# A change to a kernel

A Trainium2 kernel in raw Bass. Each change is traced through the code before it is run; then its result is given, and at the end why.

## The inputs

From the reference program:

~~~python
kernel_name = 'mk_conv_preact_d2_conv_nhwc32_3b29c3'
_drawn_inputs = setup_inputs
def setup_inputs(seed: int = 0):
    np.random.seed(seed)
    _w = jnp.asarray
    def _rec_inputs():
        import jax
        import jax.numpy as jnp
        _gk = jax.random.key(seed)
        x = -7.109e-05 + 0.9999 * jax.random.normal(jax.random.fold_in(_gk, 1), (8, 512, 512, 32), jnp.float32)
        return x
    x = _rec_inputs()
    def _L0_conv_setup():
        import jax, jax.numpy as jnp
        import numpy as np
        B, H, Wd, C = (8, 512, 512, 32)
        MODES = 32
        key = jax.random.key(seed)
        k1, k2 = jax.random.split(key)
        x = jax.random.normal(k1, (B, H, Wd, C), dtype=jnp.float32)
        scale = (2.0 / (C + C)) ** 0.5
        W = jax.random.normal(k2, (MODES, MODES, C, C), dtype=jnp.float32) * scale
        return {'x': x, 'W': W}
    _L0_conv_all = _L0_conv_setup()
    _L0_conv_in = {k: v for k, v in _L0_conv_all.items() if k in ('W', )}
    del _L0_conv_all
    def _L1_conv_setup():
        import jax, jax.numpy as jnp
        import numpy as np
        from jax import lax
        K = 5
        PAD = K - 1
        PAD_L = PAD // 2
        PAD_R = PAD - PAD_L
        def _mvcnn_down(inputs, w, b):
            kernel = jnp.transpose(w[:, :, 0, :], (1, 0, 2))
            def conv_row(x):
                return lax.conv_general_dilated(x, kernel, window_strides=(1,), padding=[(PAD_L, PAD_R)], dimension_numbers=('NWC', 'WIO', 'NWC'))
            rows = jnp.transpose(inputs, (1, 0, 2, 3))
            def step(carry, row):
                x = row + carry
                r = jax.nn.relu(conv_row(x) + b)
                return (r, r)
            init = jnp.zeros_like(rows[0])
            _, out_rows = lax.scan(step, init, rows)
            return jnp.transpose(out_rows, (1, 0, 2, 3))
        key = jax.random.key(seed)
        k1, k2 = jax.random.split(key)
        B, H, W, C = (16, 256, 256, 32)
        inputs = jax.random.normal(k1, (B, H, W, C), dtype=jnp.float32)
        w = jax.random.normal(k2, (C, K, 1, C), dtype=jnp.float32) * 0.05
        b = jnp.zeros((C,), dtype=jnp.float32)
        return {'inputs': inputs, 'w': w, 'b': b}
    _L1_conv_all = _L1_conv_setup()
    _L1_conv_in = {k: v for k, v in _L1_conv_all.items() if k in ('w', 'b', )}
    del _L1_conv_all
    return {
        "x": x,
        "L0_conv_W": _L0_conv_in["W"],
        "L1_conv_w": _L1_conv_in["w"],
        "L1_conv_b": _L1_conv_in["b"],
    }
def setup_inputs(seed=0):
    import zlib
    import numpy as np
    out = dict(_drawn_inputs(seed))
    spreads = {'L1_conv_b': (0.0, 0.1)}
    factors = {}
    for name, (base, spread) in spreads.items():
        noise = np.random.default_rng([zlib.crc32(name.encode()), seed]).standard_normal(out[name].shape)
        drawn = base * np.exp(spread * noise) if base else spread * noise
        out[name] = jnp.asarray(drawn.astype(out[name].dtype))
    for name, factor in factors.items():
        out[name] = (out[name] * factor).astype(out[name].dtype)
    return out
~~~

## The kernel

This version passes the check below. Parts that the changes do not touch are left out, as marked.

~~~python
from contextlib import ExitStack
import concourse.bass as bass
import numpy as np
from concourse import mybir
F32 = mybir.dt.float32
F32R = mybir.dt.float32r
ALU = mybir.AluOpType
ACT = mybir.ActivationFunctionType
AX = mybir.AxisListType
P = 128
BANK = 512
M = 32
GN_EPS = 1e-5
def table_layout(H):
    sizes = [("dft_h", H // P * 64), ("dft_w", 2 * 4 * 64), ("idft_h", H), ("idft_w", 4 * P),
             ("ident", P), ("ones", P), ("dc", P), ("cross", P), ("power", P), ("power0", P),
             ("same_group16", 16), ("same_group32", 32)]
    at, cols = 0, {}
    for name, n in sizes:
        cols[name] = (at, n)
        at += n
    return cols, at
def tables(H, W):
    cols, total = table_layout(H)
    out = np.zeros((P, total))
    def put(name, rows, values):
        at, n = cols[name]
        out[rows, at:at + n] = values.reshape(values.shape[0], n)
# ... lines 29 to 37 left out
    N = H * W
# ... lines 39 to 51 left out
    put("cross", rows, np.tile(2 * twice / N, 2)[:, None] * wide)
    put("power", rows, np.tile(np.where(k == 0, 0.5, 2.0) / N, 2)[:, None] * wide)
# ... lines 54 to 60 left out
def conv_preact_pair(nc, x, spec_w, conv_w, conv_b, tab, out):
    B, H, W, C = x.shape
    assert (B, W, C) == (8, 512, 32) and H % P == 0
    HH = H // P
    G = 2
    BG = B // G
    ROW = W * C
    TW = 32
    TILES = W // 2 // TW
    TILE = 2 * TW * C
    SQ_ACT = 10
    SQ_DVE = 16 - SQ_ACT
    CH = 4
    CHUNKS = H // CH
    V_DVE = C // 4
    V_ACT = C - V_DVE
    V_PART = B * CH * C // 4
    STEPS = 16
    N2 = float(2 * H * W)
    x_tiles = x.rearrange("b (hh p) (half i w) c -> b i hh p half (w c)", p=P, half=2, i=TILES)
    x_rows = x.rearrange("b h (j q) c -> b j h (q c)", q=4)
    out_rows = out.rearrange("b h (j q) c -> b j h (q c)", q=4)
    X_dram = nc.dram_tensor("modes_in", (B, 64, C, M), F32, kind="Internal").ap()
    O_dram = nc.dram_tensor("modes_out", (2 * B, M, M, C), F32, kind="Internal").ap()
    V_dram = nc.dram_tensor("row_spectra", (CHUNKS, 64, B, CH * C), F32, kind="Internal").ap()
    ctx = ExitStack()
    with ctx:
        def sb(name, cols):
            return ctx.enter_context(nc.sbuf_tensor(name, [P, cols], F32))
        def sem(name):
            return ctx.enter_context(nc.semaphore(name))
        cols, total = table_layout(H)
        T = sb("tables", total)
        def table(name, lo=0, hi=P):
            at, n = cols[name]
            return T[lo:hi, at:at + n]
        KB = 256
        arena = sb("arena", 164 * KB)
        def region(kb, size_kb):
            return arena[:, kb * KB:(kb + size_kb) * KB]
        tile = [region(32 * s, 8 * HH).rearrange("p (hh n) -> p hh n", hh=HH) for s in range(2)]
        Z = region(64, 32).rearrange("p (c w) -> p c w", c=C)
        ZT = region(96, 16).rearrange("p (c k) -> p c k", c=C)
        X = region(128, 32).rearrange("p (b n) -> p b n", b=B)
        sq = sb("sq", B * TILES * 16)
        SQ = TILE * HH // 16
# ... lines 107 to 110 left out
        XC = region(112, 16).rearrange("p (r n) -> p r n", r=2 * B)
        O = region(96, 32).rearrange("p (b n) -> p b n", b=B)
        LV = [region(64 + 16 * s, 16).rearrange("p (m d) -> p m d", d=C) for s in range(2)]
        VH = H // 2
        VS = [region(32 * s, H // 16).rearrange("p (h d) -> p h d", d=C) for s in range(2)]
# ... lines 116 to 119 left out
        Vc = [region(128 + 4 * s, 4) for s in range(2)]
# ... lines 121 to 123 left out
        V_parts = [ctx.enter_context(nc.sbuf_tensor(f"V_parts{s}", [P, G * BANK], F32R)) for s in range(2)]
        W_parts = [ctx.enter_context(nc.sbuf_tensor(f"W_parts{s}", [P, 4 * P], F32R)) for s in range(2)]
        conv = sb("conv_w", 4 * 64).rearrange("p (m n) -> p m n", m=4)
        bias, neg_bias = sb("bias", 1), sb("neg_bias", 1)
        small = sb("small", 16 * B).rearrange("p (n b) -> p n b", b=B)
# ... lines 129 to 131 left out
        ps = [ctx.enter_context(nc.psum_tensor(f"ps{i}", [P, BANK], F32)) for i in range(8)]
# ... lines 133 to 137 left out
        rowdft_done, z_copied = sem("rowdft_done"), sem("z_copied")
        zt_done, zt_copied = sem("zt_done"), sem("zt_copied")
        coldft_done, x_copied, x_stored = sem("coldft_done"), sem("x_copied"), sem("x_stored")
        xc_in, xc_scaled = sem("xc_in"), sem("xc_scaled")
        dve_step, sums_ready, sums_done = sem("dve_step"), sem("sums_ready"), sem("sums_done")
        var_ready, root_done = sem("var_ready"), sem("root_done")
        mix_done, o_copied, o_stored = sem("mix_done"), sem("o_copied"), sem("o_stored")
        o_in, lv_zero, lv_signed = sem("o_in"), sem("lv_zero"), sem("lv_signed")
        lv_in = [sem(f"lv_in{s}") for s in range(2)]
        v_done, v_copied_act, v_copied_dve = sem("v_done"), sem("v_copied_act"), sem("v_copied_dve")
        v_stored = [sem(f"v_stored{s}") for s in range(2)]
        norm1_ready = sem("norm1_ready")
        xin_in = [sem(f"xin_in{s}") for s in range(2)]
        vc_in = [sem(f"vc_in{s}") for s in range(2)]
        w_high, w_low, v_high, v_low = sem("w_high"), sem("w_low"), sem("v_high"), sem("v_low")
        y_done, x1_done, t_done, gx_done = sem("y_done"), sem("x1_done"), sem("t_done"), sem("gx_done")
        u_done, conv_done, r_done, rt_done = sem("u_done"), sem("conv_done"), sem("r_done"), sem("rt_done")
        out_done = sem("out_done")
        stored = [sem(f"stored{s}") for s in range(4)]
        def wait(eng, s, value):
            if not isinstance(value, int) or value > 0:
                eng.wait_ge(s, value)
        XT_USE = 16 * HH
        block = ctx.enter_context(nc.Block())
        @block.sync
        def _(sp):
            sp.dma_start(T[:, :], tab).then_inc(tables_in, 16)
            def load_tiles(b, first):
                for i in range(TILES):
                    if not (first and i < 2):
                        sp.wait_ge(squared, 2 * TILES * b + 2 * (i - 1))
                        sp.wait_ge(z_copied, 2 * TILES * b + 2 * (i - 1))
                    for hh in range(HH):
                        dst = tile[i % 2][:, hh, :].rearrange("p (half n) -> p half n", half=2)
                        src = x_tiles[b, i, hh] if first else x_tiles[bass.ds(b, 1), i, hh, :, :, :][0]
                        sp.dma_start(dst, src).then_inc(tile_in[i % 2], 16)
            load_tiles(0, True)
            with sp.Fori(1, B) as b:
                load_tiles(b, False)
            sp.wait_ge(squared, 2 * (B * TILES - 1))
            sp.wait_ge(z_copied, 2 * (B * TILES - 1))
            for k in range(8):
                for q in range(4):
                    src = spec_w[:, 8 * q + k].rearrange("kx c d -> c kx d")
                    sp.dma_start(spec[32 * q:32 * q + 32, k * 1024:(k + 1) * 1024]
                                 .rearrange("c (kx d) -> c kx d", d=C), src).then_inc(spec_in[k], 16)
            for part in range(2):
                sp.wait_ge(o_copied, 8 * (part + 1))
                for q in range(4):
                    at = 8 * q + 4 * part
                    sp.dma_start(O_dram[:, at:at + 4].rearrange("r k m d -> r (k m d)"),
                                 O_part[32 * q:32 * q + 16, 4096 * part:4096 * (part + 1)]).then_inc(o_stored, 16)
            sp.wait_ge(o_stored, 128)
            sp.wait_ge(lv_zero, 1)
            def load_pair(i):
                for s in range(2):
                    b = 2 * i + s
                    src = O_dram[2 * b:2 * b + 2].rearrange("ri ky kx d -> ri kx ky d")
                    for part in range(2):
                        for ri in range(2):
                            rows = 64 * s + 32 * part
                            m = 64 * s + 32 * (ri ^ part)
                            sp.dma_start(LV[i % 2][rows:rows + 32, m:m + 32, :], src[ri]).then_inc(lv_in[i % 2], 16)
            load_pair(0)
            for ri in range(2):
                sp.dma_start(O[32 * ri:32 * ri + 32],
                             O_dram.rearrange("(b ri) ky kx d -> ri ky b (kx d)", ri=2)[ri]).then_inc(o_in, 16)
            load_pair(1)
            for n in range(8):
                i, half = n // 2, n % 2
                sp.wait_ge(v_copied_act, V_ACT * (n + 1))
                sp.wait_ge(v_copied_dve, V_DVE * (n + 1))
                for s in range(2):
                    dst = V_dram[VH // CH * half:VH // CH * (half + 1), :, 2 * i + s].rearrange("n k m -> k n m")
                    sp.dma_start(dst, VS[n % 2][64 * s:64 * s + 64].rearrange("k (n h) d -> k n (h d)", h=CH)
                                 ).then_inc(v_stored[n % 2], 16)
                if half and i < 2:
                    load_pair(i + 2)
            def load_spectra(c, slot):
                wait(sp, v_low, 4 * (c - 1))
                sp.wait_ge(sums_ready, 2)
                for part in range(2):
                    src = V_dram[bass.ds(c, 1)][0].rearrange("k b m -> k (b m)")
                    sp.dma_start(Vc[slot % 2][64 * part:64 * part + 64, :], src).then_inc(vc_in[slot % 2], 16)
            def load_rows(c, slot):
                wait(sp, x1_done, 8 * c - 8)
                sp.wait_ge(v_copied_act, V_ACT * 8)
                for b in range(B):
                    sp.dma_start(x_in[slot % 2][:, b], x_rows[b, :, bass.ds(CH * c, CH), :]
                                 ).then_inc(xin_in[slot % 2], 16)
            def store_chunk(c, c_slot):
                sp.wait_ge(out_done, 8 * c + 8)
                sp.wait_ge(norm1_ready, 1)
                for b in range(B):
                    sp.dma_start(out_rows[b, :, bass.ds(CH * c, CH), :], x1[c_slot][:, b]
                                 ).then_inc(stored[c_slot], 16)
            load_rows(0, 0)
            for s in range(2):
                sp.wait_ge(v_stored[s], 4 * 32)
            load_spectra(0, 0)
            load_spectra(1, 1)
            load_rows(1, 1)
            for c in range(2, 4):
                load_spectra(c, c)
                load_rows(c, c)
# ... lines 243 to 258 left out
        def _(pool):
            nc.gpsimd.memset(conv[:, :, :], 0.0).then_inc(conv_zero, 1)
            pool.wait_ge(conv_zero, 1)
            n = 0
            for m, (shift, first) in enumerate(((-4, 0), (0, 0), (0, 2), (4, 2))):
                for i in range(4):
                    for o in range(first, first + 2):
                        tap = i + shift - o + 2
                        if 0 <= tap < 5:
                            pool.dma_start(conv[32 * i:32 * i + 32, m, 32 * (o % 2):32 * (o % 2) + 32],
                                           conv_w[:, tap, 0, :]).then_inc(conv_in, 16)
                            n += 1
            assert n == 20
            for i in range(4):
                pool.dma_start(bias[32 * i:32 * i + 32, :], conv_b.rearrange("(c n) -> c n", n=1)).then_inc(bias_in, 16)
            def turn_modes(b):
                pool.wait_ge(x_copied, 2 * b + 2)
                pool.dma_start(X_dram[bass.ds(b, 1)].rearrange("b k c m -> k b (c m)"),
                               X[0:64, bass.ds(b, 1), :]).then_inc(x_stored, 16)
                pool.wait_ge(x_stored, 16 * b + 16)
                for q in range(4):
                    for ri in range(2):
                        src = X_dram[bass.ds(b, 1), 32 * ri + 8 * q:32 * ri + 8 * q + 8][0]
                        dst = XC[32 * q:32 * q + 32, bass.ds(2 * b + ri, 1), :].rearrange("c r (k m) -> c (r k) m", k=8)
                        pool.dma_start(dst, src.rearrange("k c m -> c k m")).then_inc(xc_in, 16)
            with pool.Fori(0, B) as b:
                turn_modes(b)
            pool.wait_ge(coldft_done, 4 * B)
            for s in range(2):
                nc.gpsimd.memset(LV[s][0:64, 64:128, :], 0.0)
                last = nc.gpsimd.memset(LV[s][64:128, 0:64, :], 0.0)
            last.then_inc(lv_zero, 1)
        @block.tensor
        def _(pe):
            pe.wait_ge(tables_in, 16)
            dft_h = table("dft_h").rearrange("p (hh k) -> p hh k", hh=HH)
            dft_w = table("dft_w").rearrange("p (s w k) -> p s w k", s=2, w=4)
            ident = table("ident")
            def row_dft(b, i):
                pe.wait_ge(tile_in[i % 2], XT_USE * (TILES // 2 * b + i // 2 + 1))
                for blk in range(2):
                    n = 2 * TILES * b + 2 * i + blk
                    wait(pe, z_copied, n - 3)
                    for hh in range(HH):
                        for half in range(2):
                            at = half * TW * C + blk * BANK
                            last = nc.tensor.matmul(ps[(2 * i + blk) % 4][64 * half:64 * half + 64, :],
                                                    dft_h[:, hh, :], tile[i % 2][:, hh, at:at + BANK],
                                                    start=(hh == 0), stop=(hh == HH - 1))
                    last.then_inc(rowdft_done, 1)
            def transpose_z(b, sub, m):
                if m == 0:
                    pe.wait_ge(z_copied, 16 * b + 8 * sub + 8)
                wait(pe, zt_copied, 16 * b + 8 * sub + m - 1)
                for c in range(4):
                    last = nc.tensor.transpose(ps[4 + m % 2][:, P * c:P * (c + 1)],
                                               Z[:, 4 * m + c, P * sub:P * (sub + 1)], ident)
                last.then_inc(zt_done, 1)
            def column_dft(b, sub, e):
                pe.wait_ge(zt_copied, 16 * b + 8 * sub + 4 * e + 4)
                if sub == 0:
                    wait(pe, x_copied, 2 * b + e - 1)
                for k in range(4):
                    half, cs = k // 2, k % 2
                    at = 64 * half + 32 * cs
                    last = nc.tensor.matmul(ps[6 + e][0:64, :], dft_w[:, cs, 2 * half + sub, :],
                                            ZT[:, 16 * e:16 * e + 16, at:at + 32],
                                            start=(sub == 0 and k == 0), stop=(sub == 1 and k == 3))
                last.then_inc(coldft_done, 1)
            def behind(b, i, first):
                if first and i < 4:
                    return
                if i == 0:
                    column_dft(b - 1, 0, 1)
                if i == 4 and not first:
                    column_dft(b - 1, 1, 1)
                prev, sub = (b - 1, 1) if i < 4 else (b, 0)
                for m in (2 * (i % 4), 2 * (i % 4) + 1):
                    transpose_z(prev, sub, m)
                if i % 4 == 2:
                    column_dft(prev, sub, 0)
            def forward(b, first):
                for i in range(TILES):
                    row_dft(b, i)
                    behind(b, i, first)
# ... lines 344 to 365 left out
                                                start=True, stop=True)
                last.then_inc(mix_done, 1)
            idft_h = table("idft_h")
            n = 0
            for i in range(4):
                pe.wait_ge(lv_signed, i + 1)
                for half in range(2):
                    for d in range(C):
                        if n % 4 == 3:
                            wait(pe, v_copied_dve, n // 4)
                        else:
                            wait(pe, v_copied_act, 3 * (n // 4 - 1) + n % 4 + 1)
                        nc.tensor.matmul(ps[n % 4][:, 0:VH], LV[i % 2][:, :, d],
                                         idft_h[:, VH * half:VH * (half + 1)],
                                         start=True, stop=True).then_inc(v_done, 1)
                        n += 1
            pe.wait_ge(sums_ready, 2)
            nc.tensor.matmul(ps[4][:, 0:C * B], table("cross", 0, 64), R1[0:64, :], start=True, stop=False)
            nc.tensor.matmul(ps[4][:, 0:C * B], table("power", 0, 64), R2[0:64, :], start=False, stop=False)
            nc.tensor.matmul(ps[4][:, 0:C * B], table("power0", 0, 64), R3[0:64, :], start=False, stop=True)
            nc.tensor.matmul(ps[5][:, 0:C * B], table("dc", 0, 64),
                             O[0:64, :, 0:C], start=True, stop=True).then_inc(sums_done, 1)
            def column_idft(n, c, slot, q, g):
                if q == 0 and g == 0:
                    pe.wait_ge(v_low, 4 * (c + 1))
                wait(pe, x1_done, 2 * (n - 1) + g + 1)
                for part in range(2):
                    last = nc.tensor.matmul(ps[g][:, :], W_parts[part][:, P * q:P * (q + 1)],
                                            V_parts[slot % 2][:, BANK * g:BANK * (g + 1)],
                                            start=(part == 0), stop=(part == 1))
                last.then_inc(y_done, 1)
            def transpose_x1(n, slot, q, k):
                wait(pe, gx_done, 2 * (n - 1) + k + 1)
                for h in range(CH):
                    last = nc.tensor.transpose(ps[2 + k][:, P * h:P * (h + 1)], x1[slot][:, 2 * q + k, h, :], ident)
                last.then_inc(t_done, 1)
            def convolve(t, g):
                pe.wait_ge(u_done, 2 * t + g + 1)
                wait(pe, r_done, 2 * (t - 1) + g + 1)
                bank = ps[4 + g]
                for m, shift in ((0, 0), (2, 1), (1, 1), (3, 2)):
                    half = m // 2
                    last = nc.tensor.matmul(bank[64 * half:64 * half + 64, :], conv[:, m, :],
                                            u[g][:, :, shift:shift + P], start=(m % 2 == 0) if half == 0 else (m == 2),
                                            stop=(m % 2 == 1))
                last.then_inc(conv_done, 1)
            def transpose_r(t, t_slot, g):
                pe.wait_ge(r_done, 2 * t + g + 1)
                wait(pe, out_done, 2 * (t - 1) + g + 1)
                for b in range(BG):
                    last = nc.tensor.transpose(ps[6 + g][:, P * b:P * (b + 1)],
                                               r[g][t_slot % 2][:, P * b:P * (b + 1)], ident)
                last.then_inc(rt_done, 1)
            def prep_t(n, s):
                slot, q = s // 4, s % 4
                if q == 0:
                    pe.wait_ge(x1_done, 2 * n + 8)
                for k in range(2):
                    transpose_x1(n, slot % 4, q, k)
            pe.wait_ge(w_low, 1)
            for n in range(9):
                for g in range(G):
                    column_idft(n, n // 4, n // 4, n % 4, g)
            for n in range(5):
                prep_t(n, n)
            def steps(it):
                known = isinstance(it, int)
                for s in range(STEPS):
                    t = STEPS * it + s
                    slot, q = (s + 9) // 4, (s + 9) % 4
                    for g in range(G):
                        convolve(t, g)
                        if g == 1:
                            transpose_r(t, s, 0)
                        elif not (known and t == 0):
                            transpose_r(t - 1, s - 1, 1)
                        if not (known and t + 9 >= H):
                            column_idft(t + 9, 4 * it + slot, slot, q, g)
                    if not (known and t + 5 >= H):
                        prep_t(t + 5, s + 5)
# ... lines 446 to 452 left out
        def _(act):
# ... lines 454 to 476 left out
            def evac(s, e):
                act.wait_ge(mix_done, e + s + 1)
                for q in range(4):
                    dst = O_part[32 * q:32 * q + 16, bass.ds(BANK * (e + s), BANK)]
                    last = nc.scalar.activation(dst, ps[4 * s + q][32 * q:32 * q + 16, :], ACT.Copy)
                last.then_inc(o_copied, 1)
            with act.Fori(0, 8) as it:
                for s in range(2):
                    evac(s, 2 * it)
            for n in range(8):
                if n >= 2:
                    act.wait_ge(v_stored[n % 2], 32 * (n // 2))
                for d in range(C):
                    if d % 4 == 3:
                        continue
                    act.wait_ge(v_done, C * n + d + 1)
                    nc.scalar.activation(VS[n % 2][:, :, d], ps[d % 4][:, 0:VH], ACT.Copy).then_inc(v_copied_act, 1)
            act.wait_ge(var_ready, 2)
            nc.scalar.activation(small[:, 9, :], small[:, 8, :], ACT.Sqrt).then_inc(root_done, 1)
            def relu(t, t_slot, g):
                if isinstance(t, int) and t == H - 1:
                    act.wait_ge(conv_done, 2 * t + g + 1)
                else:
                    act.wait_ge(u_done, 2 * t + g + 3)
                wait(act, rt_done, 2 * (t - 2) + g + 1)
                nc.scalar.activation(r[g][t_slot % 2], ps[4 + g][:, :], ACT.Relu, bias=bias[:, 0:1]).then_inc(r_done, 1)
            def normalise(n, s):
                slot, q = s // 4, s % 4
                if q == 0:
                    wait(act, u_done, 2 * n - 8)
                for k in range(2):
                    b = 2 * q + k
                    act.wait_ge(t_done, 2 * n + k + 1)
                    nc.scalar.activation(gx[slot % 2][:, b], ps[2 + k][:, :].rearrange("p (h j) -> p h j", h=CH),
                                         ACT.Identity, scale=small[:, 11, b:b + 1],
                                         bias=small[:, 13, b:b + 1]).then_inc(gx_done, 1)
            def spectra_high(c, slot, k):
                if k == 0:
                    wait(act, y_done, 8 * c - 8)
                    act.wait_ge(vc_in[slot % 2], 32 * (slot // 2 + 1) + 16 * (c - slot))
                part = slice(V_PART * k, V_PART * (k + 1))
                nc.scalar.activation(V_parts[slot % 2][:, part], Vc[slot % 2][:, part], ACT.Copy).then_inc(v_high, 1)
            act.wait_ge(norm1_ready, 1)
            act.wait_ge(bias_in, 64)
            for c in range(3):
                for k in range(4):
                    spectra_high(c, c, k)
            spectra_high(3, 3, 0)
            for n in range(5):
                normalise(n, n)
            def steps(it):
                known = isinstance(it, int)
                for s in range(STEPS):
                    t = STEPS * it + s
                    relu(t, s, 0)
                    relu(t, s, 1)
                    if not (known and t + 5 >= H):
                        normalise(t + 5, s + 5)
                    slot, k = (s + 13) // 4, (s + 13) % 4
                    if not (known and 4 * it + slot >= CHUNKS):
                        spectra_high(4 * it + slot, slot, k)
# ... lines 538 to 542 left out
        def _(dve):
            chain = [0]
            def link(ins):
                chain[0] += 1
                ins.then_inc(dve_step, 1)
                dve.wait_ge(dve_step, chain[0])
# ... lines 549 to 552 left out
            def copy_zt(b, sub, m):
                dve.wait_ge(zt_done, 16 * b + 8 * sub + m + 1)
                wait(dve, coldft_done, 4 * b + 2 * sub + m // 4 - 1)
                nc.vector.tensor_copy(ZT[:, 4 * m:4 * m + 4, :],
                                      ps[4 + m % 2][:, :].rearrange("p (c k) -> p c k", c=4)).then_inc(zt_copied, 1)
            def copy_modes(b, e):
                dve.wait_ge(coldft_done, 4 * b + e + 3)
                dst = X[0:64, bass.ds(b, 1), BANK * e:BANK * (e + 1)].rearrange("p b n -> p (b n)")
                nc.vector.tensor_copy(dst, ps[6 + e][0:64, :]).then_inc(x_copied, 1)
            def behind(b, i, first):
                if first and i < 4:
                    return
                prev, sub = (b - 1, 1) if i < 4 else (b, 0)
                for m in (2 * (i % 4), 2 * (i % 4) + 1):
                    copy_zt(prev, sub, m)
                if not first and i in (3, 5):
                    copy_modes(b - 1, (i - 3) // 2)
# ... lines 570 to 602 left out
            def group_sum(dst, bank, n, mask):
                v = masked[:, 0:B * n].rearrange("p (b g) -> p b g", b=B)
                m = table(mask).rearrange("p (b g) -> p b g", b=1).broadcast_to([P, B, n])
                link(nc.vector.tensor_tensor(v, bank[:, 0:B * n].rearrange("p (b g) -> p b g", b=B), m, ALU.mult))
                link(nc.vector.tensor_reduce(dst, v, AX.X, ALU.add))
            def variance(total, total_sq, mean, var, tmp):
                link(nc.vector.tensor_scalar(mean, total, 1.0 / N2, None, ALU.mult))
                link(nc.vector.tensor_tensor(tmp, mean, mean, ALU.mult))
                link(nc.vector.scalar_tensor_tensor(var, total_sq, 1.0 / N2, tmp, ALU.mult, ALU.subtract))
                nc.vector.tensor_scalar(var, var, 0.0, GN_EPS, ALU.max, ALU.add).then_inc(var_ready, 1)
            def reciprocal_root(var, root, tmp, dst):
                link(nc.vector.reciprocal(tmp, root))
                link(nc.vector.tensor_tensor(tmp, tmp, var, ALU.mult))
                link(nc.vector.tensor_tensor(tmp, tmp, root, ALU.add))
                link(nc.vector.tensor_scalar(tmp, tmp, 0.5, None, ALU.mult))
                link(nc.vector.reciprocal(dst, tmp))
            group_sum(small[:, 0, :], ps[0], 16, "same_group16")
            group_sum(small[:, 1, :], ps[1], 32, "same_group32")
            variance(small[:, 1, :], small[:, 0, :], small[:, 5, :], small[:, 2, :], small[:, 4, :])
            dve.wait_ge(root_done, 1)
            reciprocal_root(small[:, 2, :], small[:, 3, :], small[:, 4, :], small[:, 6, :])
            dve.wait_ge(xc_in, 16 * 8 * B)
            zero_mode = XC[0:32, :, 0].rearrange("p (b ri) -> p b ri", ri=2)[:, :, 0]
            link(nc.vector.scalar_tensor_tensor(zero_mode, small[0:32, 1, :], -0.5, zero_mode, ALU.mult, ALU.add))
            for b in range(B):
                ins = nc.vector.tensor_scalar(XC[:, 2 * b:2 * b + 2, :], XC[:, 2 * b:2 * b + 2, :],
                                              small[:, 6, b:b + 1], None, ALU.mult)
            ins.then_inc(xc_scaled, 1)
            def sign_pair(i):
                dve.wait_ge(lv_in[i % 2], 128 * (i // 2 + 1))
                for s in range(2):
                    v = LV[i % 2][64 * s + 32:64 * s + 64, 64 * s:64 * s + 32, :]
                    ins = nc.vector.tensor_scalar(v, v, -1.0, None, ALU.mult)
                ins.then_inc(lv_signed, 1)
            def image_sums(b, step):
                pr = prod[0:64, 0:C * M].rearrange("p (c m) -> p c m", m=M)
                o_t = O[0:64, b].rearrange("p (m c) -> p c m", c=C)
                cs = slice(C * b, C * (b + 1))
                if step == 0:
                    return nc.vector.tensor_tensor(pr, X[0:64, b].rearrange("p (c m) -> p c m", m=M), o_t, ALU.mult)
                if step == 1:
                    return nc.vector.tensor_reduce(R1[0:64, cs], pr, AX.X, ALU.add)
                if step == 2:
                    return nc.vector.tensor_tensor(pr, o_t, o_t, ALU.mult)
                nc.vector.tensor_copy(R3[0:64, cs], pr[:, :, 0])
                return nc.vector.tensor_reduce(R2[0:64, cs], pr, AX.X, ALU.add)
            sign_pair(0)
            sign_pair(1)
            dve.wait_ge(o_in, 32)
            for m in range(8):
                if m in (3, 5):
                    sign_pair(m // 2 + 1)
                if m >= 2:
                    dve.wait_ge(v_stored[m % 2], 32 * (m // 2))
                for d in range(3, C, 4):
                    dve.wait_ge(v_done, C * m + d + 1)
                    nc.vector.tensor_copy(VS[m % 2][:, :, d], ps[3][:, 0:VH]).then_inc(v_copied_dve, 1)
                    if d % 8 == 7:
                        ins = image_sums(m, d // 8)
                        if m < 7 or d < C - 1:
                            link(ins)
            ins.then_inc(sums_ready, 1)
            dve.wait_ge(sums_done, 2)
            group_sum(small[:, 7, :], ps[4], 32, "same_group32")
            link(nc.vector.tensor_tensor(small[:, 7, :], small[:, 7, :], small[:, 0, :], ALU.add))
            group_sum(small[:, 10, :], ps[5], 32, "same_group32")
            link(nc.vector.tensor_tensor(small[:, 10, :], small[:, 10, :], small[:, 1, :], ALU.add))
            variance(small[:, 10, :], small[:, 7, :], small[:, 12, :], small[:, 8, :], small[:, 4, :])
            dve.wait_ge(root_done, 2)
            reciprocal_root(small[:, 8, :], small[:, 9, :], small[:, 4, :], small[:, 11, :])
            link(nc.vector.tensor_tensor(small[:, 13, :], small[:, 12, :], small[:, 11, :], ALU.mult))
            link(nc.vector.tensor_scalar(small[:, 13, :], small[:, 13, :], -1.0, bias[:, 0:1], ALU.mult, ALU.add))
            for g in range(G):
                nc.vector.memset(u[g][:, :, 0:1], 0.0)
                ins = nc.vector.memset(u[g][:, :, 129:130], 0.0)
            ins.then_inc(norm1_ready, 1)
            def spectra_low(c, slot, k):
                dve.wait_ge(v_high, 4 * c + k + 1)
                part = slice(V_PART * k, V_PART * (k + 1))
                low = V_parts[slot % 2][64:128, part]
                nc.vector.tensor_tensor(low, Vc[slot % 2][64:128, part], low.bitcast(F32), ALU.subtract).then_inc(v_low, 1)
            def add_y(n, s, it, g):
                slot, q = s // 4, s % 4
                if q == 0 and g == 0:
                    dve.wait_ge(xin_in[slot % 2], 128 * (slot // 2 + 1) + 256 * it)
                    wait(dve, stored[slot % 4], 128 * (slot // 4) + 128 * it)
                dve.wait_ge(y_done, 2 * n + g + 1)
                src = x_in[slot % 2][:, BG * g:BG * (g + 1), :, C * q:C * (q + 1)]
                dst = x1[slot % 4][:, BG * g:BG * (g + 1), :, C * q:C * (q + 1)]
                y = ps[g][:, :].rearrange("p (b h c) -> p b h c", b=BG, h=CH)
                nc.vector.tensor_tensor(dst, y, src, ALU.add).then_inc(x1_done, 1)
            def next_u(t, s, g):
                slot, row = (s + 1) // 4, (s + 1) % 4
                dve.wait_ge(conv_done, 2 * t + g + 1)
                if row == 0:
                    dve.wait_ge(gx_done, 2 * (t + 1) + 4 * g + 4)
                nc.vector.scalar_tensor_tensor(
                    u[g][:, :, 1:129], ps[4 + g][:, :].rearrange("p (b j) -> p b j", b=BG), neg_bias[:, 0:1],
                    gx[slot % 2][:, BG * g:BG * (g + 1), row, :], ALU.max, ALU.add).then_inc(u_done, 1)
            def add_r(t, s, g):
                dve.wait_ge(rt_done, 2 * t + g + 1)
                v = x1[s // 4 % 4][:, BG * g:BG * (g + 1), s % 4, :]
                nc.vector.tensor_tensor(v, ps[6 + g][:, :].rearrange("p (b n) -> p b n", b=BG), v,
                                        ALU.add).then_inc(out_done, 1)
            for n in range(9):
                if n % 4 == 0:
                    for k in range(4):
                        spectra_low(n // 4, n // 4, k)
                for g in range(G):
                    add_y(n, n, 0, g)
            spectra_low(3, 3, 0)
# ... lines 714 to 717 left out
            def steps(it):
                known = isinstance(it, int)
                for s in range(STEPS):
                    t = STEPS * it + s
                    for g in range(G):
                        if not (known and t + 1 >= H):
                            next_u(t, s, g)
                        if g == 1:
                            add_r(t, s, 0)
                        elif not (known and t == 0):
                            add_r(t - 1, s + STEPS - 1, 1)
                        if not (known and t + 9 >= H):
                            add_y(t + 9, s + 9, it, g)
                    slot, k = (s + 13) // 4, (s + 13) % 4
                    if not (known and 4 * it + slot >= CHUNKS):
                        spectra_low(4 * it + slot, slot, k)
# ... lines 734 to 738 left out
_INS = ["x", "L0_conv_W", "L1_conv_w", "L1_conv_b"]
def kernel(**inputs):
# ... lines 741 to 748 left out
    for name, a in named + [("tables", tables(shape[1], shape[2]))]:
        arrays[f"in_{name}_dram"] = a
        args.append(nc.dram_tensor(f"in_{name}_dram", a.shape, _mybir.dt.from_np(a.dtype), kind="ExternalInput").ap())
    args.append(nc.dram_tensor("out_0_dram", shape, _mybir.dt.float32, kind="ExternalOutput").ap())
# ... lines 753 to 756 left out
~~~

## The check

Each version is built for the chip and then run in the instruction-level simulator with its race detector on. The run must end, and the outputs must be finite and agree with the reference within bounds. A version can fail by a data race, a semaphore race, a deadlock, NaN or inf, wrong values, a read of memory that it has not written, or a refusal by the build. The simulator fills memory that was never written with NaN and refuses most reads of bytes that still belong to an earlier tile.

## Change 1, to the kernel above

~~~diff
--- before.py
+++ after.py
@@ -76,6 +76,7 @@
     V_ACT = C - V_DVE
     V_PART = B * CH * C // 4
     STEPS = 16
+    SPECTRA = [(0, 0), (0, 1), (1, 0), (1, 1), (2, 0), (3, 0), (2, 1), (3, 1)]
     N2 = float(2 * H * W)
     x_tiles = x.rearrange("b (hh p) (half i w) c -> b i hh p half (w c)", p=P, half=2, i=TILES)
     x_rows = x.rearrange("b h (j q) c -> b j h (q c)", q=4)
@@ -158,6 +159,16 @@
             if not isinstance(value, int) or value > 0:
                 eng.wait_ge(s, value)
         XT_USE = 16 * HH
+        def turn_modes(eng, b):
+            eng.wait_ge(x_copied, 2 * b + 2)
+            eng.dma_start(X_dram[bass.ds(b, 1)].rearrange("b k c m -> k b (c m)"),
+                          X[0:64, bass.ds(b, 1), :]).then_inc(x_stored, 16)
+            eng.wait_ge(x_stored, 16 * b + 16)
+            for q in range(4):
+                for ri in range(2):
+                    src = X_dram[bass.ds(b, 1), 32 * ri + 8 * q:32 * ri + 8 * q + 8][0]
+                    dst = XC[32 * q:32 * q + 32, bass.ds(2 * b + ri, 1), :].rearrange("c r (k m) -> c (r k) m", k=8)
+                    eng.dma_start(dst, src.rearrange("k c m -> c k m")).then_inc(xc_in, 16)
         block = ctx.enter_context(nc.Block())
         @block.sync
         def _(sp):
@@ -181,6 +192,7 @@
                     src = spec_w[:, 8 * q + k].rearrange("kx c d -> c kx d")
                     sp.dma_start(spec[32 * q:32 * q + 32, k * 1024:(k + 1) * 1024]
                                  .rearrange("c (kx d) -> c kx d", d=C), src).then_inc(spec_in[k], 16)
+            turn_modes(sp, B - 1)
             for part in range(2):
                 sp.wait_ge(o_copied, 8 * (part + 1))
                 for q in range(4):
@@ -203,16 +215,18 @@
                 sp.dma_start(O[32 * ri:32 * ri + 32],
                              O_dram.rearrange("(b ri) ky kx d -> ri ky b (kx d)", ri=2)[ri]).then_inc(o_in, 16)
             load_pair(1)
-            for n in range(8):
-                i, half = n // 2, n % 2
+            def store_row_spectra(n):
+                i, half = SPECTRA[n]
                 sp.wait_ge(v_copied_act, V_ACT * (n + 1))
                 sp.wait_ge(v_copied_dve, V_DVE * (n + 1))
                 for s in range(2):
                     dst = V_dram[VH // CH * half:VH // CH * (half + 1), :, 2 * i + s].rearrange("n k m -> k n m")
                     sp.dma_start(dst, VS[n % 2][64 * s:64 * s + 64].rearrange("k (n h) d -> k n (h d)", h=CH)
                                  ).then_inc(v_stored[n % 2], 16)
-                if half and i < 2:
-                    load_pair(i + 2)
+            for n in range(6):
+                store_row_spectra(n)
+                if n in (1, 3):
+                    load_pair(n // 2 + 2)
             def load_spectra(c, slot):
                 wait(sp, v_low, 4 * (c - 1))
                 sp.wait_ge(sums_ready, 2)
@@ -221,7 +235,6 @@
                     sp.dma_start(Vc[slot % 2][64 * part:64 * part + 64, :], src).then_inc(vc_in[slot % 2], 16)
             def load_rows(c, slot):
                 wait(sp, x1_done, 8 * c - 8)
-                sp.wait_ge(v_copied_act, V_ACT * 8)
                 for b in range(B):
                     sp.dma_start(x_in[slot % 2][:, b], x_rows[b, :, bass.ds(CH * c, CH), :]
                                  ).then_inc(xin_in[slot % 2], 16)
@@ -231,12 +244,16 @@
                 for b in range(B):
                     sp.dma_start(out_rows[b, :, bass.ds(CH * c, CH), :], x1[c_slot][:, b]
                                  ).then_inc(stored[c_slot], 16)
+            for s in range(2):
+                sp.wait_ge(v_stored[s], 3 * 32)
+            load_spectra(0, 0)
+            load_spectra(1, 1)
+            store_row_spectra(6)
             load_rows(0, 0)
+            store_row_spectra(7)
+            load_rows(1, 1)
             for s in range(2):
                 sp.wait_ge(v_stored[s], 4 * 32)
-            load_spectra(0, 0)
-            load_spectra(1, 1)
-            load_rows(1, 1)
             for c in range(2, 4):
                 load_spectra(c, c)
                 load_rows(c, c)
@@ -271,18 +288,8 @@
             assert n == 20
             for i in range(4):
                 pool.dma_start(bias[32 * i:32 * i + 32, :], conv_b.rearrange("(c n) -> c n", n=1)).then_inc(bias_in, 16)
-            def turn_modes(b):
-                pool.wait_ge(x_copied, 2 * b + 2)
-                pool.dma_start(X_dram[bass.ds(b, 1)].rearrange("b k c m -> k b (c m)"),
-                               X[0:64, bass.ds(b, 1), :]).then_inc(x_stored, 16)
-                pool.wait_ge(x_stored, 16 * b + 16)
-                for q in range(4):
-                    for ri in range(2):
-                        src = X_dram[bass.ds(b, 1), 32 * ri + 8 * q:32 * ri + 8 * q + 8][0]
-                        dst = XC[32 * q:32 * q + 32, bass.ds(2 * b + ri, 1), :].rearrange("c r (k m) -> c (r k) m", k=8)
-                        pool.dma_start(dst, src.rearrange("k c m -> c k m")).then_inc(xc_in, 16)
-            with pool.Fori(0, B) as b:
-                turn_modes(b)
+            with pool.Fori(0, B - 1) as b:
+                turn_modes(pool, b)
             pool.wait_ge(coldft_done, 4 * B)
             for s in range(2):
                 nc.gpsimd.memset(LV[s][0:64, 64:128, :], 0.0)
@@ -366,25 +373,28 @@
                                                 start=True, stop=True)
                 last.then_inc(mix_done, 1)
             idft_h = table("idft_h")
-            n = 0
-            for i in range(4):
+            def row_idft(step):
+                i, half = SPECTRA[step]
                 pe.wait_ge(lv_signed, i + 1)
-                for half in range(2):
-                    for d in range(C):
-                        if n % 4 == 3:
-                            wait(pe, v_copied_dve, n // 4)
-                        else:
-                            wait(pe, v_copied_act, 3 * (n // 4 - 1) + n % 4 + 1)
-                        nc.tensor.matmul(ps[n % 4][:, 0:VH], LV[i % 2][:, :, d],
-                                         idft_h[:, VH * half:VH * (half + 1)],
-                                         start=True, stop=True).then_inc(v_done, 1)
-                        n += 1
+                for d in range(C):
+                    n = C * step + d
+                    if n % 4 == 3:
+                        wait(pe, v_copied_dve, n // 4)
+                    else:
+                        wait(pe, v_copied_act, 3 * (n // 4 - 1) + n % 4 + 1)
+                    nc.tensor.matmul(ps[n % 4][:, 0:VH], LV[i % 2][:, :, d],
+                                     idft_h[:, VH * half:VH * (half + 1)],
+                                     start=True, stop=True).then_inc(v_done, 1)
+            for step in range(5):
+                row_idft(step)
             pe.wait_ge(sums_ready, 2)
             nc.tensor.matmul(ps[4][:, 0:C * B], table("cross", 0, 64), R1[0:64, :], start=True, stop=False)
             nc.tensor.matmul(ps[4][:, 0:C * B], table("power", 0, 64), R2[0:64, :], start=False, stop=False)
             nc.tensor.matmul(ps[4][:, 0:C * B], table("power0", 0, 64), R3[0:64, :], start=False, stop=True)
             nc.tensor.matmul(ps[5][:, 0:C * B], table("dc", 0, 64),
                              O[0:64, :, 0:C], start=True, stop=True).then_inc(sums_done, 1)
+            for step in range(5, 8):
+                row_idft(step)
             def column_idft(n, c, slot, q, g):
                 if q == 0 and g == 0:
                     pe.wait_ge(v_low, 4 * (c + 1))
@@ -426,8 +436,8 @@
             for n in range(9):
                 for g in range(G):
                     column_idft(n, n // 4, n // 4, n % 4, g)
-            for n in range(5):
-                prep_t(n, n)
+                if n >= 4:
+                    prep_t(n - 4, n - 4)
             def steps(it):
                 known = isinstance(it, int)
                 for s in range(STEPS):
@@ -483,16 +493,27 @@
             with act.Fori(0, 8) as it:
                 for s in range(2):
                     evac(s, 2 * it)
+            def spectra_high(c, slot, k):
+                if k == 0:
+                    wait(act, y_done, 8 * c - 8)
+                    act.wait_ge(vc_in[slot % 2], 32 * (slot // 2 + 1) + 16 * (c - slot))
+                part = slice(V_PART * k, V_PART * (k + 1))
+                nc.scalar.activation(V_parts[slot % 2][:, part], Vc[slot % 2][:, part], ACT.Copy).then_inc(v_high, 1)
             for n in range(8):
                 if n >= 2:
                     act.wait_ge(v_stored[n % 2], 32 * (n // 2))
+                if n == 7:
+                    for c in range(2):
+                        for k in range(4):
+                            spectra_high(c, c, k)
                 for d in range(C):
+                    if n == 6 and d == C // 2:
+                        act.wait_ge(var_ready, 2)
+                        nc.scalar.activation(small[:, 9, :], small[:, 8, :], ACT.Sqrt).then_inc(root_done, 1)
                     if d % 4 == 3:
                         continue
                     act.wait_ge(v_done, C * n + d + 1)
                     nc.scalar.activation(VS[n % 2][:, :, d], ps[d % 4][:, 0:VH], ACT.Copy).then_inc(v_copied_act, 1)
-            act.wait_ge(var_ready, 2)
-            nc.scalar.activation(small[:, 9, :], small[:, 8, :], ACT.Sqrt).then_inc(root_done, 1)
             def relu(t, t_slot, g):
                 if isinstance(t, int) and t == H - 1:
                     act.wait_ge(conv_done, 2 * t + g + 1)
@@ -510,19 +531,13 @@
                     nc.scalar.activation(gx[slot % 2][:, b], ps[2 + k][:, :].rearrange("p (h j) -> p h j", h=CH),
                                          ACT.Identity, scale=small[:, 11, b:b + 1],
                                          bias=small[:, 13, b:b + 1]).then_inc(gx_done, 1)
-            def spectra_high(c, slot, k):
-                if k == 0:
-                    wait(act, y_done, 8 * c - 8)
-                    act.wait_ge(vc_in[slot % 2], 32 * (slot // 2 + 1) + 16 * (c - slot))
-                part = slice(V_PART * k, V_PART * (k + 1))
-                nc.scalar.activation(V_parts[slot % 2][:, part], Vc[slot % 2][:, part], ACT.Copy).then_inc(v_high, 1)
             act.wait_ge(norm1_ready, 1)
             act.wait_ge(bias_in, 64)
-            for c in range(3):
-                for k in range(4):
-                    spectra_high(c, c, k)
-            spectra_high(3, 3, 0)
+            for k in range(4):
+                spectra_high(2, 2, k)
             for n in range(5):
+                if n == 3:
+                    spectra_high(3, 3, 0)
                 normalise(n, n)
             def steps(it):
                 known = isinstance(it, int)
@@ -649,25 +664,32 @@
             sign_pair(0)
             sign_pair(1)
             dve.wait_ge(o_in, 32)
-            for m in range(8):
-                if m in (3, 5):
-                    sign_pair(m // 2 + 1)
+            def copy_row_spectra(m, sums):
                 if m >= 2:
                     dve.wait_ge(v_stored[m % 2], 32 * (m // 2))
                 for d in range(3, C, 4):
                     dve.wait_ge(v_done, C * m + d + 1)
                     nc.vector.tensor_copy(VS[m % 2][:, :, d], ps[3][:, 0:VH]).then_inc(v_copied_dve, 1)
-                    if d % 8 == 7:
-                        ins = image_sums(m, d // 8)
-                        if m < 7 or d < C - 1:
+                    if sums:
+                        ins = image_sums(2 * m + d // 16, d // 4 % 4)
+                        if m == 3 and d == C - 1:
+                            ins.then_inc(sums_ready, 1)
+                        else:
                             link(ins)
-            ins.then_inc(sums_ready, 1)
+            for m in range(4):
+                if m == 3:
+                    sign_pair(2)
+                copy_row_spectra(m, True)
+            copy_row_spectra(4, False)
+            sign_pair(3)
+            copy_row_spectra(5, False)
             dve.wait_ge(sums_done, 2)
             group_sum(small[:, 7, :], ps[4], 32, "same_group32")
             link(nc.vector.tensor_tensor(small[:, 7, :], small[:, 7, :], small[:, 0, :], ALU.add))
             group_sum(small[:, 10, :], ps[5], 32, "same_group32")
             link(nc.vector.tensor_tensor(small[:, 10, :], small[:, 10, :], small[:, 1, :], ALU.add))
             variance(small[:, 10, :], small[:, 7, :], small[:, 12, :], small[:, 8, :], small[:, 4, :])
+            copy_row_spectra(6, False)
             dve.wait_ge(root_done, 2)
             reciprocal_root(small[:, 8, :], small[:, 9, :], small[:, 4, :], small[:, 11, :])
             link(nc.vector.tensor_tensor(small[:, 13, :], small[:, 12, :], small[:, 11, :], ALU.mult))
@@ -681,6 +703,10 @@
                 part = slice(V_PART * k, V_PART * (k + 1))
                 low = V_parts[slot % 2][64:128, part]
                 nc.vector.tensor_tensor(low, Vc[slot % 2][64:128, part], low.bitcast(F32), ALU.subtract).then_inc(v_low, 1)
+            for c in range(2):
+                for k in range(4):
+                    spectra_low(c, c, k)
+            copy_row_spectra(7, False)
             def add_y(n, s, it, g):
                 slot, q = s // 4, s % 4
                 if q == 0 and g == 0:
@@ -705,9 +731,12 @@
                 nc.vector.tensor_tensor(v, ps[6 + g][:, :].rearrange("p (b n) -> p b n", b=BG), v,
                                         ALU.add).then_inc(out_done, 1)
             for n in range(9):
-                if n % 4 == 0:
+                if n == 0:
+                    dve.wait_ge(v_stored[0], 4 * 32)
+                if n == 8:
+                    dve.wait_ge(v_stored[1], 4 * 32)
                     for k in range(4):
-                        spectra_low(n // 4, n // 4, k)
+                        spectra_low(2, 2, k)
                 for g in range(G):
                     add_y(n, n, 0, g)
             spectra_low(3, 3, 0)
~~~

### Trace

1. Hunks, in order.
- `SPECTRA`: step order of (pair, half).
- `turn_modes(eng, b)` becomes shared. SP runs b=7, pool runs b=0..6. Touches X, X_dram, XC, `x_copied`, `x_stored`, `xc_in`.
- SP: `store_row_spectra(n)` follows SPECTRA; six stores, spectra loads, then stores 6 and 7 mixed with `load_rows`, which loses its `v_copied_act` wait. Touches VS, V_dram, Vc, x_in.
- PE: `row_idft(step)`; the sums matmuls move after step 4; `prep_t` is interleaved with `column_idft`. Touches ps[0..5].
- ACT: `spectra_high` for chunks 0 and 1 before step 7; Sqrt inside step 6.
- DVE: `image_sums` finish in steps 0..3; `sign_pair` moves; `copy_row_spectra` 6 and 7 are interleaved; `spectra_low` for chunks 0 and 1 before copy 7; new `v_stored` waits before `add_y`.

2. Step order against LV slots. Steps 0,1 use pair 0 (LV[0]); 2,3 pair 1 (LV[1]); 4,6 pair 2 (LV[0]); 5,7 pair 3 (LV[1]). `load_pair` runs at n=1 (pair 2) and n=3 (pair 3), after `v_copied_act` 48/96 and `v_copied_dve` 16/32, so the matmuls on the old pair have ended. PE waits `lv_signed` i+1: 3 at step 4, 4 at step 5. Closed.

3. V_dram. Steps 0..5 write half 0 of all four pairs, plus half 1 of pairs 0 and 1. Chunks 0 and 1 lie in half 0 (VH//CH = 64 chunks). SP waits `v_stored[s]` at 96 = 3 stores × 2 DMAs × 16, before issuing store 6. Later loads wait for 128. Closed.

4. `turn_modes` on two queues. Pool, b=0: waits `x_copied` 2, stores, waits `x_stored` 16. Middle, b=3: waits 8, then 64. Last, b=6: `x_copied` 14, a store adding 16, then `x_stored` 112. SP, b=7: `x_copied` 16, a store adding 16 to the same `x_stored`, then waits 128.
Question: can SP's increments help meet the pool's 112? Before its call SP waits on `squared`, `z_copied` and then `x_copied` 16. The last comes from `copy_modes`, which DVE starts on `coldft_done`. No printed line makes PE, DVE or SP wait for the pool's b=6 store before SP's b=7 store; X slots differ by b, so the DVE needs none.
The Trainium skill's DMA page says each participating engine posts its own +1, and that two DMAs in flight sharing a semaphore can let a wait pass before the earlier one has fully landed. With `x_stored` at 96, eight increments of b=6 and eight of b=7 give 112. The pool would then read X_dram for b=6 before it has landed.
Formerly the pool itself waited 112 before issuing b=7, and that wait ordered the two. The new code lost it. This is a semaphore race on the pool's wait. SP's own 128 needs all increments, so that wait is sound; `xc_in` is waited only at its total of 1024.

5. Does hidden code close step 4? Parts of forward and squares are left out. The printed pool and SP code does not supply an order, and the wait that did is removed. In usual timing b=6 lands long before `x_copied` 16, but that is timing, not an order.

6. Sums. Steps m=0..3 run indices 2m + d//16: d=3,7,11,15 give b=2m with image step 0..3; d=19..31 give b=2m+1. All eight b are covered. The last operation at m=3, d=31 increments `sums_ready`, while the others are linked. PE waits `sums_ready` 2 after step 4, before R1..R3 are read. Vc overlays X b=0,1 and is loaded only after `sums_ready` 2. Closed.

7. Deadlock. DVE: copies 4 and 5, `sums_done`, variance, copy 6, `root_done`. ACT Sqrt in step 6 at d=16 needs `var_ready` 2, issued before copy 6. ACT before step 7 needs `vc_in`, which SP gives after six stores; `spectra_low` needs `v_high`; copy 7 follows. The cycle is absent.

8. PSUM hand-over from step 7 to `column_idft`. Last matmuls: n=252 on ps[0], 253 on ps[1], 254 on ps[2], 255 on ps[3]. The greatest ACT wait on PE is at n=254: 3·62+3 = 189, the copy of n=250. Copies 252, 253 and 254 are counts 190, 191 and 192.
Next PE waits `w_low` 1 and `v_low` 4. `v_low` is now reached by `spectra_low(0)`, before `copy_row_spectra(7)`. For n=0 the `x1_done` value is not positive, so that wait vanishes. Nothing printed holds the ps[0] write for ACT's read at count 190, nor ps[1] for 191.
Formerly `v_low` came behind `vc_in`, behind `v_stored` 128, behind all copies. `w_low`'s increment is left out; PE needs it for the first y, so it cannot come from the lines after the nine `add_y` trips. What it follows otherwise is unseen. The Trainium skill says cross-engine access to one PSUM bank and quadrant must be semaphore-guarded. So a data race on ps[0] and ps[1] is a second finding.

9. VS against x1, and x_in against LV. Their layouts are left out. `load_rows(0)` follows copies of step 6 (LV[0]'s last), and `load_rows(1)` those of step 7 (LV[1]'s last). `add_y` waits `v_stored[0]` 128 at n=0 and `v_stored[1]` 128 at n=8. These fit an overlay but cannot be proved.

10. Weighing. Two orders were dropped: SP's b=7 increment against the pool's wait at 112, and ACT's last copies against PE's first `column_idft`. Both are missing on every schedule as orderings. The `x_stored` one is met first, in the forward phase, long before step 7. The forecast is a semaphore race on `x_stored`, with the PSUM data race on ps[0] as the next candidate.

Verdict before the run: it fails with a semaphore race (chance of passing: 7 in 100).

### Result

The version failed with a semaphore race.

~~~text
SemaphoreRace: SP (I-331) increments semaphore 123:x_stored from 112 to 128 and is not ordered after Pool (I-10213)'s wait for it >= 16, which can be met by Pool (I-1094) (incremented it to 16) and also by this update: on hardware the wait may pass after either.
~~~

## Trying a fix

Step 4 found it: SP's b=7 store takes `x_stored` from 112 to 128 unordered after Pool's wait, b=0's for 16 in the message. SP must first wait for Pool's 112. Step 8's missing guard is mended too: PE must wait for ACT's 192 copies before `column_idft`.

~~~diff
--- before.py
+++ after.py
@@ -193,4 +193,5 @@
                     sp.dma_start(spec[32 * q:32 * q + 32, k * 1024:(k + 1) * 1024]
                                  .rearrange("c (kx d) -> c kx d", d=C), src).then_inc(spec_in[k], 16)
+            sp.wait_ge(x_stored, 16 * (B - 1))
             turn_modes(sp, B - 1)
             for part in range(2):
@@ -434,4 +435,5 @@
                     transpose_x1(n, slot % 4, q, k)
             pe.wait_ge(w_low, 1)
+            pe.wait_ge(v_copied_act, V_ACT * 8)
             for n in range(9):
                 for g in range(G):
~~~

SP's store now follows all seven Pool increments, so it cannot stand in for one. PE's wait for 192 also covers `ps[2]`; `ps[3]` follows copy 7 through `x1_done`. Neither wait closes a cycle: Pool's stores need only `x_copied`, and ACT's last copies need only matmuls already issued. The overlays of `x1` and `x_in` rest on left-out lines and are the main remaining risk. Chance of passing: 85 in 100.

The patched version stopped with an error in the simulator.

~~~text
RuntimeError: Attempt to update semaphore #123 x_stored but it's being used by a software dma
~~~

### A second try, on top of the first

The first try's order was right but its patch fell short: the semaphore race is no longer the message, and another fault that it hid shows. `x_stored` (#123) is used by Pool's DMAs, which are software DMAs, and SP's b=7 store in the shared `turn_modes` updates the same semaphore; the simulator refuses that whatever the order. The change's call `turn_modes(sp, B - 1)` set it off. The same slip stands at `xc_in`: Pool's 7 × 8 DMAs bring 896 and SP's 8 bring 128 of the 1024 that DVE awaits. A repair can give SP its own semaphore for each. SP then waits for 16 on its own store, the added wait for 112 becomes needless, and DVE waits for 896 and 128 separately.

~~~diff
--- before.py
+++ after.py
@@ -141,4 +141,5 @@
         coldft_done, x_copied, x_stored = sem("coldft_done"), sem("x_copied"), sem("x_stored")
         xc_in, xc_scaled = sem("xc_in"), sem("xc_scaled")
+        x_stored_last, xc_in_last = sem("x_stored_last"), sem("xc_in_last")
         dve_step, sums_ready, sums_done = sem("dve_step"), sem("sums_ready"), sem("sums_done")
         var_ready, root_done = sem("var_ready"), sem("root_done")
@@ -160,14 +161,14 @@
                 eng.wait_ge(s, value)
         XT_USE = 16 * HH
-        def turn_modes(eng, b):
+        def turn_modes(eng, b, store_sem, turn_sem, count):
             eng.wait_ge(x_copied, 2 * b + 2)
             eng.dma_start(X_dram[bass.ds(b, 1)].rearrange("b k c m -> k b (c m)"),
-                          X[0:64, bass.ds(b, 1), :]).then_inc(x_stored, 16)
-            eng.wait_ge(x_stored, 16 * b + 16)
+                          X[0:64, bass.ds(b, 1), :]).then_inc(store_sem, 16)
+            eng.wait_ge(store_sem, count)
             for q in range(4):
                 for ri in range(2):
                     src = X_dram[bass.ds(b, 1), 32 * ri + 8 * q:32 * ri + 8 * q + 8][0]
                     dst = XC[32 * q:32 * q + 32, bass.ds(2 * b + ri, 1), :].rearrange("c r (k m) -> c (r k) m", k=8)
-                    eng.dma_start(dst, src.rearrange("k c m -> c k m")).then_inc(xc_in, 16)
+                    eng.dma_start(dst, src.rearrange("k c m -> c k m")).then_inc(turn_sem, 16)
         block = ctx.enter_context(nc.Block())
         @block.sync
@@ -193,6 +194,5 @@
                     sp.dma_start(spec[32 * q:32 * q + 32, k * 1024:(k + 1) * 1024]
                                  .rearrange("c (kx d) -> c kx d", d=C), src).then_inc(spec_in[k], 16)
-            sp.wait_ge(x_stored, 16 * (B - 1))
-            turn_modes(sp, B - 1)
+            turn_modes(sp, B - 1, x_stored_last, xc_in_last, 16)
             for part in range(2):
                 sp.wait_ge(o_copied, 8 * (part + 1))
@@ -291,5 +291,5 @@
                 pool.dma_start(bias[32 * i:32 * i + 32, :], conv_b.rearrange("(c n) -> c n", n=1)).then_inc(bias_in, 16)
             with pool.Fori(0, B - 1) as b:
-                turn_modes(pool, b)
+                turn_modes(pool, b, x_stored, xc_in, 16 * b + 16)
             pool.wait_ge(coldft_done, 4 * B)
             for s in range(2):
@@ -639,5 +639,6 @@
             dve.wait_ge(root_done, 1)
             reciprocal_root(small[:, 2, :], small[:, 3, :], small[:, 4, :], small[:, 6, :])
-            dve.wait_ge(xc_in, 16 * 8 * B)
+            dve.wait_ge(xc_in, 16 * 8 * (B - 1))
+            dve.wait_ge(xc_in_last, 16 * 8)
             zero_mode = XC[0:32, :, 0].rearrange("p (b ri) -> p b ri", ri=2)[:, :, 0]
             link(nc.vector.scalar_tensor_tensor(zero_mode, small[0:32, 1, :], -0.5, zero_mode, ALU.mult, ALU.add))
~~~

Each semaphore is now raised by one queue only, and each wait asks for the full count of that queue: 16 per store, 896 and 128 at DVE. No SP increment can meet a Pool wait. Two more semaphores are needed; #123 leaves likely room below 256. A left-out wait on `xc_in` at 1024 would hang, though none is likely. The later phases, with the PE wait for 192, are still untested. Chance of passing: 84 in 100.

The patched version passed the check.

The last run confirms that the patch, not run on a chip, passes the check. It cures the `x_stored` fault and gives up nothing of the change there. The `xc_in` split and PE's wait were not tested alone; the latter asks 192 where 190 and 191 would free the first two banks. "whatever the order": the refusal names no order. "only matmuls already issued": ACT's step 7 also waits on `vc_in`.

## Why change 1 failed

An increment that a `>=` wait did not count is safe when it is ordered after that wait, or after the increments that the wait counted; otherwise it races where the wait can be met also by it, as here. Formerly the pool's own program order, with a wait between stores, gave this.

The first try gave the second order, and the simulator then refused another queue's update of a semaphore that a software DMA uses. That rule comes from its message; separate semaphores meet both.

On a chip, two DMAs in flight on one semaphore can let a wait pass before the earlier one has landed, by the Trainium skill's DMA page, so the pool could copy stale `X_dram` into `XC`.

The trace in hindsight. Step 4 decided the race. It judged SP's wait at 128 and the `xc_in` total sound by counting; the first try showed that the simulator refuses SP's update of a semaphore in use by a software DMA, which the trace did not foresee. For `xc_in` this follows from the same rule and was not run alone.

Step 5's words that the ordering wait "is removed" are wrong: the pool still waits for 112 at b=6, and what went is that wait's place ahead of the b=7 store in one queue. Its "usual timing" is a guess, though the race message's 112 agrees with it for that run.

Step 8's second fault was not run as a failure. The patched version closes it by PE's wait for `v_copied_act` 192; `ps[3]` is covered through `x1_done`. The step left out `ps[2]`: no printed line of the change orders ACT's copy at count 192 ahead of the first `prep_t`, which waits only for `x1_done` 8. The step partly rests on the left-out increment of `w_low`, so step 10's "on every schedule" says too much for it. Step 9 rests on the left-out layouts of `x1` and `x_in`; those of `VS` and `LV` are printed, against its wording.

To carry over. When one trip of a loop that waits on partial semaphore counts moves to another queue, check that its increment is ordered after each wait on that semaphore that does not count it, or after the increments that such a wait counts, and that the two queues may share it at all; a semaphore of its own for that queue settles both.
